# Merging the high and low probability buffers so that one DMA transpose per unit serves both, with the buffers and semaphores renamed to match

A Trainium2 kernel in raw Bass, reviewed for correctness before it was run.

## The reference

~~~python
import numpy as np
import jax
import jax.numpy as jnp
def _softmax(x, axis=-1):
    return jax.nn.softmax(x, axis=axis)
def _gelu(x):
    return jax.nn.gelu(x, approximate=True)
def _silu(x):
    return jax.nn.silu(x)
def _sigmoid(x):
    return jax.nn.sigmoid(x)
def _layernorm(x, axis=-1, eps=1e-05):
    m = jnp.mean(x, axis=axis, keepdims=True)
    v = jnp.var(x, axis=axis, keepdims=True)
    return (x - m) / jnp.sqrt(v + eps)
def _scatter_add(tgt, idx, src, axis=0):
    return tgt.at[idx].add(src)
def _segment_sum(src, seg, n):
    return jax.ops.segment_sum(src, seg, n)
kernel_name = 'mk_adj_preln_d2_adj_r2_1d5219'
def setup_inputs(seed: int=0):
    np.random.seed(seed)
    _w = jnp.asarray
    def _rec_inputs():
        import jax
        import jax.numpy as jnp
        _gk = jax.random.key(seed)
        x = -0.0002928 + 1 * jax.random.normal(jax.random.fold_in(_gk, 1), (2048, 256), jnp.float32)
        _a = jax.random.bernoulli(jax.random.fold_in(_gk, 2), 0.0078125, (2048, 2048))
        _a = jnp.logical_or(_a, jnp.swapaxes(_a, -1, -2))
        _a = jnp.logical_or(_a, jnp.eye(2048, dtype=bool))
        _af = _a.astype(jnp.float32)
        _af = _af * jax.random.uniform(jax.random.fold_in(_gk, 3), (2048, 2048), jnp.float32, 0.05, 1000000000.0)
        adj = _af
        return (x, adj)
    x, adj = _rec_inputs()
    def _L0_gnn_setup():
        import jax, jax.numpy as jnp
        import numpy as np
        N_HEADS = 4
        N_HIDDEN = 256
        SLOPE = 0.01
        NEG = -1000000000.0
        key = jax.random.key(seed)
        k1, k2, k3, k4 = jax.random.split(key, 4)
        N, F_IN = (4096, 256)
        h = jax.random.normal(k1, (N, F_IN), dtype=jnp.float32)
        W = jax.random.normal(k2, (F_IN, N_HIDDEN * N_HEADS), dtype=jnp.float32) * 0.05
        a = jax.random.normal(k3, (N_HEADS, 2 * N_HIDDEN, 1), dtype=jnp.float32) * 0.05
        adj_mat = jnp.where(jax.random.uniform(k4, (N, N)) < 0.01, 0.0, NEG).astype(jnp.float32)
        return {'h': h, 'adj_mat': adj_mat, 'W': W, 'a': a}
    _L0_gnn_all = _L0_gnn_setup()
    _L0_gnn_in = {k: v for k, v in _L0_gnn_all.items() if k in ('W', 'a')}
    del _L0_gnn_all
    def _L1_gnn_setup():
        import jax, jax.numpy as jnp
        import numpy as np
        N = 4096
        F_IN = 256
        F_OUT = 256
        DENSITY = 0.01
        key = jax.random.key(seed)
        k_x, k_adj, k_w, k_b = jax.random.split(key, 4)
        input_features = jax.random.normal(k_x, (N, F_IN), dtype=jnp.float32)
        adj = (jax.random.uniform(k_adj, (N, N)) < DENSITY).astype(jnp.float32)
        idx = jnp.arange(N)
        adj = adj.at[idx, idx].set(1.0)
        W = jax.random.normal(k_w, (F_IN, F_OUT), dtype=jnp.float32) / np.sqrt(F_IN)
        b = jax.random.normal(k_b, (F_OUT,), dtype=jnp.float32) * 0.01
        return {'input_features': input_features, 'adj': adj, 'W': W, 'b': b}
    _L1_gnn_all = _L1_gnn_setup()
    _L1_gnn_in = {k: v for k, v in _L1_gnn_all.items() if k in ('W', 'b')}
    del _L1_gnn_all
    return {'x': x, 'adj': adj, 'L0_gnn_W': _L0_gnn_in['W'], 'L0_gnn_a': _L0_gnn_in['a'], 'L1_gnn_W': _L1_gnn_in['W'], 'L1_gnn_b': _L1_gnn_in['b']}
def reference(x, adj, L0_gnn_W, L0_gnn_a, L1_gnn_W, L1_gnn_b):
    import jax
    import jax.numpy as jnp
    def _L0_gnn_ref(h, adj_mat, W, a):
        import jax, jax.numpy as jnp
        import numpy as np
        N_HEADS = 4
        N_HIDDEN = 256
        SLOPE = 0.01
        NEG = -1000000000.0
        N = h.shape[0]
        ht = (h @ W).reshape(N, N_HEADS, N_HIDDEN).transpose(1, 0, 2)
        a_src = a[:, :N_HIDDEN, 0]
        a_dst = a[:, N_HIDDEN:, 0]
        src = jnp.einsum('hnd,hd->hn', ht, a_src)
        dst = jnp.einsum('hnd,hd->hn', ht, a_dst)
        e = jax.nn.leaky_relu(src[:, :, None] + dst[:, None, :], SLOPE) + adj_mat[None]
        att = jax.nn.softmax(e, axis=-1)
        h_prime = jnp.einsum('hij,hjd->hid', att, ht)
        return h_prime.mean(axis=0)
    def _L1_gnn_ref(input_features, adj, W, b):
        import jax, jax.numpy as jnp
        import numpy as np
        N = 4096
        F_IN = 256
        F_OUT = 256
        DENSITY = 0.01
        A = (adj != 0).astype(input_features.dtype)
        hidden = input_features @ W + b
        deg = jnp.sum(A, axis=0)
        return A @ hidden / deg[:, None]
    h = jnp.maximum(_layernorm(x, axis=-1), 0.0)
    x = x + _L0_gnn_ref(h, adj, L0_gnn_W, L0_gnn_a)
    h = jnp.maximum(_layernorm(x, axis=-1), 0.0)
    x = x + _L1_gnn_ref(h, adj, L1_gnn_W, L1_gnn_b)
    return x
_drawn_inputs = setup_inputs
def setup_inputs(seed=0):
    import zlib
    import numpy as np
    out = dict(_drawn_inputs(seed))
    spreads = {}
    factors = {'L1_gnn_b': 6.897}
    for name, (base, spread) in spreads.items():
        noise = np.random.default_rng([zlib.crc32(name.encode()), seed]).standard_normal(out[name].shape)
        drawn = base * np.exp(spread * noise) if base else spread * noise
        out[name] = jnp.asarray(drawn.astype(out[name].dtype))
    for name, factor in factors.items():
        out[name] = (out[name] * factor).astype(out[name].dtype)
    return out
~~~

## The kernel before

This version passed the check below.

Parts that the change does not touch are left out, as marked.

~~~python
from contextlib import ExitStack
import concourse.bass as bass
from concourse import mybir
P = 128
N = 2048
F = 256
HEADS = 4
NB = N // P
FK = F // P
UNITS = NB * HEADS
BUFS = 4
SLOPE = 0.01
EPS = 1e-5
P_SCALE = 2.0 ** 15
H_SCALE = 2.0 ** 11
W_SCALE = 1.0 / (HEADS * P_SCALE * H_SCALE)
def gnn_kernel(nc, x, adj, w0, a0, w1, b1, out):
    fp32 = mybir.dt.float32
    f32r = mybir.dt.float32r
    fp16 = mybir.dt.float16
    bf16 = mybir.dt.bfloat16
    u8 = mybir.dt.uint8
    ALU = mybir.AluOpType
    ACT = mybir.ActivationFunctionType
    x1_dram = nc.dram_tensor("x1_scratch", (N, F), fp32, kind="Internal").ap()
    hid_dram = nc.dram_tensor("hidden_scratch", (N, F), fp32, kind="Internal").ap()
    dst_dram = nc.dram_tensor("dst_scratch", (HEADS, N), fp32, kind="Internal").ap()
# ... lines 28 to 30 left out
    with ctx:
        where = {"": (nc.sbuf_base + 63) // 64 * 64}
        def size(shape, dt):
            n = 1
            for s in shape[1:]:
                n *= s
            return n * {fp32: 4, f32r: 4, fp16: 2, bf16: 2, u8: 1}[dt]
        def place(name, shape, dt):
            at = where[""]
# ... lines 40 to 42 left out
            return nc.alloc_sbuf_tensor_at(name, shape, dt, offset=at)
        def alias(name, shape, dt, over, skip=0):
            return nc.alloc_sbuf_tensor_at(name, shape, dt, offset=where[over] + skip)
        D = place("dst_rows", [P, HEADS, N], fp32)
        AT = place("mask_t", [P, NB, N], u8)
        H = place("h_split", [P, NB, 2 * F], fp16)
        W = place("w0_split", [P, FK, HEADS, 2 * F], f32r)
        E = place("logits", [P, HEADS, N], fp32)
        B = place("adj_dst", [P, 2, N], fp32)
        ADJ = place("adj_rows", [P, N], fp32)
        MR = place("mask_rows", [P, N], bf16)
        MT = place("mask_cols", [P, NB, P], bf16)
        PA = place("probs_hi", [P, 2, N], fp16)
        PB = place("probs_lo", [P, 2, N], fp16)
        TA = place("probs_hi_t", [P, 2, NB, P], fp16)
        TB = place("probs_lo_t", [P, 2, NB, P], fp16)
        U = place("u_rows", [P, F], fp32)
        UH = place("u_half", [P, F], fp32)
        UT = place("u_t", [P, 2, F], f32r)
        W1 = place("w1", [P, FK, F], fp32)
        B1 = place("b1_rows", [P, F], fp32)
        XR = place("x_res", [P, F], fp32)
        X1 = place("x1", [P, F], fp32)
        HN1 = place("x1_norm", [P, F], fp32)
        HT1 = place("h1_t", [P, FK, P], fp32)
        HID = place("hidden", [P, F], fp32)
        ident = place("ident", [P, P], fp32)
        src = place("src_bias", [P, UNITS], fp32)
        nmax = place("neg_max", [P, HEADS], fp32)
        rsum = place("row_sum", [P, HEADS], fp32)
        power = place("power", [P, 4], fp32)
        veps = place("var_eps", [P, 1], fp32)
        rinv = place("row_inv", [P, HEADS], fp32)
        stat = place("stat", [P, 6], fp32)
        mv = place("mean_var", [P, 2], fp32)
        rstd = place("rstd", [P, 1], fp32)
        deg = place("deg", [P, NB], fp32)
        rdeg = place("rdeg", [P, NB], fp32)
        XA = alias("x_all", [P, NB, F], fp32, "logits", 4 * 2 * N)
        WR = alias("w0_raw", [P, FK, HEADS, F], fp32, "adj_dst")
        AB = alias("a_rows", [P, HEADS, 2 * F], fp32, "adj_dst", 4 * N)
        HT = alias("h_t", [P, FK, N], fp32, "probs_hi_t")
        o = 0
        WA = alias("wa", [P, FK, 2, HEADS], fp32, "probs_lo", o)
        o += 4 * FK * 2 * HEADS
        ST = alias("x_stats", [P, NB, 6], fp32, "probs_lo", o)
        o += 4 * NB * 6
        MV = alias("x_mean_var", [P, NB, 2], fp32, "probs_lo", o)
        o += 4 * NB * 2
        VE = alias("x_var_eps", [P, NB], fp32, "probs_lo", o)
        o += 4 * NB
        RS = alias("x_rstd", [P, NB], fp32, "probs_lo", o)
        o += 4 * NB
        MB = alias("x_bias", [P, NB], fp32, "probs_lo", o)
        o += 4 * NB
        JUNK = alias("junk", [P, FK * 2 * HEADS, F], fp32, "logits")
        SD = alias("src_dst_rows", [2 * HEADS, N], fp32, "probs_hi")
        HIN = alias("hidden_in", [P, NB, F], fp32, "adj_dst")
        HS = alias("hidden_split", [P, NB, 2 * F], f32r, "logits")
        X1R = alias("x1_in", [P, NB, F], fp32, "h_split")
        MC = alias("mask_columns", [P, BUFS, NB, P], f32r, "probs_hi")
        OH = alias("out_half", [P, BUFS, F], fp32, "dst_rows")
        OX = alias("out_half_x1", [P, BUFS, F], fp32, "dst_rows", 4 * BUFS * F)
        OUT = alias("out_rows", [P, 2, F], fp32, "dst_rows", 8 * BUFS * F)
        def psum(name, cols):
            return ctx.enter_context(nc.psum_tensor(name, [P, cols], fp32))
        PP = [psum(f"ps_pair{i}", 4 * F) for i in range(2)]
        PU = [t[:, 0:F] for t in PP]
        PH, PG = PP[0][:, 2 * F:3 * F], PP[1][:, 2 * F:3 * F]
        ACC = [psum(f"ps_acc{i}", 2 * F) for i in range(2)]
        PO = psum("ps_out", 2 * F)
        PX = psum("ps_rows", 2 * F)
        PD = [PP[1][:, 0:4 * P], PP[1][:, 4 * P:8 * P], ACC[0], ACC[1]]
        PS = [ACC[0], ACC[1], PO, PX]
        def sem(name):
            return ctx.enter_context(nc.semaphore(name))
# ... lines 119 to 130 left out
        h_transposed, ht_ready = sem("h_transposed"), sem("ht_ready")
        wa_ready, w_lo_ready = sem("wa_ready"), sem("w_lo_ready")
        sd_summed, sd_ready = sem("sd_summed"), sem("sd_ready")
        dst0_spread, dst0_ready = sem("dst0_spread"), sem("dst0_ready")
        src_transposed, src_ready = sem("src_transposed"), sem("src_ready")
        adj_dst0_ready = sem("adj_dst0_ready")
        adj_dst_ready = sem("adj_dst_ready")
        relu_ready = sem("relu_ready")
        logits_ready = sem("logits_ready")
        probs_ready = sem("probs_ready")
        rinv_ready = sem("rinv_ready")
        probs_hi_ready, probs_lo_ready = sem("probs_hi_ready"), sem("probs_lo_ready")
        hi_in = [sem("hi_in0"), sem("hi_in1")]
        lo_in = [sem("lo_in0"), sem("lo_in1")]
        hi_multiplied, unit_multiplied = sem("hi_multiplied"), sem("unit_multiplied")
        half_ready, u_ready = sem("half_ready"), sem("u_ready")
        u_transposed, ut_hi_ready, ut_lo_ready = sem("u_transposed"), sem("ut_hi_ready"), sem("ut_lo_ready")
        w_multiplied = sem("w_multiplied")
        mask_rows_ready = sem("mask_rows_ready")
        mask_in, mask_ready = sem("mask_in"), sem("mask_ready")
        x1_ready, stat_ready, mv_ready = sem("x1_ready"), sem("stat_ready"), sem("mv_ready")
        veps_ready, rstd_ready = sem("veps_ready"), sem("rstd_ready")
        norm1_ready, h1_transposed, h1_ready, hid_summed, hid_ready = (
            sem("norm1_ready"), sem("h1_transposed"), sem("h1_ready"), sem("hid_summed"),
            sem("hid_ready"))
        hid_hi_ready, hid_lo_ready = sem("hid_hi_ready"), sem("hid_lo_ready")
# ... lines 157 to 161 left out
        HALF = NB // 2
        BACK = NB - 2
        EARLY = BACK - 1
        PARTS = [(0, HALF), (HALF, EARLY), (EARLY, BACK)]
        AC = [ACC[0], ACC[1], PX, PO]
        def has(u):
            return not isinstance(u, int) or 0 <= u < UNITS
        def block_loop(eng, body, first=3, last=2):
            for ib in range(first):
# ... lines 171 to 179 left out
        def _(sp):
# ... lines 181 to 187 left out
            sp.dma_start(B1[:, :], b1.partition_broadcast(P)).then_inc(b1_in, 16)
            def passed(b):
                if not isinstance(b, int):
                    sp.sem_inc(passed_sp, 1)
            def store_hidden(b):
                sp.wait_ge(hid_ready, b + 1)
                passed(b)
                sp.dma_start(hid_dram[bass.ds(b * P, P), :], HID[:, :]).then_inc(hid_stored, 16)
            def store_x1(b):
                sp.wait_ge(x1_ready, b + 1)
                passed(b)
                sp.dma_start(x1_dram[bass.ds(b * P, P), :], X1[:, :]).then_inc(x1_stored, 16)
            def load_adj(ib):
                sp.wait_ge(adj_dst_ready, 4 * ib - 2)
                passed(ib)
                sp.wait_ge(mask_rows_ready, ib)
                passed(ib)
                sp.dma_start(ADJ[:, :], adj[bass.ds(ib * P, P), :]).then_inc(adj_in, 16)
            def transpose_hi(u, e):
                sp.wait_ge(probs_hi_ready, u + 1)
                passed(u)
                if not isinstance(u, int) or u >= 2:
                    sp.wait_ge(hi_multiplied, u - 1)
                    passed(u)
                sp.dma_start_transpose(TA[:, e, :, :], PA[:, e, :]).then_inc(hi_in[e], 16)
            def transpose_lo(u, e):
                sp.wait_ge(probs_lo_ready, u + 1)
                passed(u)
                if not isinstance(u, int) or u >= 2:
                    sp.wait_ge(unit_multiplied, u - 1)
                    passed(u)
                sp.dma_start_transpose(TB[:, e, :, :], PB[:, e, :]).then_inc(lo_in[e], 16)
            def transpose_mask(b):
                sp.wait_ge(mask_rows_ready, b + 1)
                passed(b)
                if not isinstance(b, int) or b >= 1:
                    sp.wait_ge(mask_ready, b)
                    passed(b)
                sp.dma_start_transpose(MT[:, :, :], MR[:, :]).then_inc(mask_in, 16)
            def load_hidden(lo, hi, n):
                sp.dma_start(HIN[:, lo:hi, :], blocks(hid_dram)[:, lo:hi, :]).then_inc(hid_in[n], 16)
            def slot(ib, h):
                u = 4 * ib + h
                if has(u + 2):
                    transpose_hi(u + 2, h % 2)
                if h == 2 and isinstance(ib, int) and ib == 0:
                    load_adj(2)
                if h == 3:
                    if not isinstance(ib, int) or ib >= 2:
                        store_hidden(ib - 2)
                    if not isinstance(ib, int) or ib >= 1:
                        store_x1(ib - 1)
                    sp.dma_start(XR[:, :], x[bass.ds(ib * P, P), :]).then_inc(xres_in, 16)
                if has(u + 2):
                    transpose_lo(u + 2, h % 2)
                if h == 1 and not (isinstance(ib, int) and (ib == 0 or ib + 2 >= NB)):
                    load_adj(ib + 2)
                if h == 1 and not final(ib):
                    transpose_mask(ib + 1)
                if final(ib) and h <= 1:
                    if h == 0:
                        sp.wait_ge(hid_stored, 16 * EARLY)
                        sp.wait_ge(logits_ready, UNITS)
                    load_hidden(*PARTS[h], h)
            transpose_mask(0)
            sp.wait_ge(sd_ready, 4)
            sp.dma_start(dst_dram, SD[HEADS:2 * HEADS, :]).then_inc(dst_stored, 16)
            sp.wait_ge(dst_stored, 16)
            for h in range(1, HEADS):
                sp.dma_start(D[:, h, :], dst_dram[h, :].partition_broadcast(P)).then_inc(dst_in[h], 16)
            transpose_hi(0, 0)
            transpose_lo(0, 0)
            load_adj(1)
            transpose_hi(1, 1)
            transpose_lo(1, 1)
            def body(ib):
                for h in range(HEADS):
                    slot(ib, h)
            block_loop(sp, body)
            sp.wait_ge(hid_stored, 16 * BACK)
            load_hidden(*PARTS[2], 2)
            sp.wait_ge(x1_stored, 16 * (NB - 1))
            sp.wait_ge(unit_multiplied, UNITS)
            sp.dma_start(X1R[:, 0:NB - 1, :], blocks(x1_dram)[:, 0:NB - 1, :]).then_inc(x1_in, 16)
            def store(ib, j):
                sp.wait_ge(out_ready, ib + 1)
                passed(ib)
                sp.dma_start(out[bass.ds(ib * P, P), :], OUT[:, j, :]).then_inc(out_stored[j], 16)
            with sp.Fori(0, NB // 2) as pair:
# ... lines 277 to 281 left out
        def _(pool):
# ... lines 283 to 288 left out
            for g in range(4):
                c = slice(4 * g, 4 * g + 4)
                pool.wait_ge(x_var_ready, g + 1)
                nc.gpsimd.tensor_scalar(VE[:, c], MV[:, c, 1], EPS, None, ALU.add).then_inc(x_veps_ready, 1)
                pool.wait_ge(x_veps_ready, g + 1)
                nc.gpsimd.tensor_tensor(RS[:, c], VE[:, c], power[:, :], ALU.pow).then_inc(x_rstd_ready, 1)
            for g in range(4):
                pool.wait_ge(h_ready, g + 1)
# ... lines 297 to 341 left out
        def _(act):
            def h_relu(g):
                act.wait_ge(x_bias_ready, g + 1)
                for b in range(4 * g, 4 * g + 4):
                    last = nc.scalar.activation(XA[:, b, :], XA[:, b, :], ACT.Relu, scale=RS[:, b:b + 1],
                                                bias=MB[:, b:b + 1])
                last.then_inc(h_ready, 1)
            def h_columns(g):
                act.wait_ge(h_transposed, g + 1)
                nc.scalar.activation(
                    HT[:, :, 4 * g * P:(4 * g + 4) * P].rearrange("p k (b c) -> p b k c", b=4),
                    PP[g % 2][:, :].rearrange("p (b k c) -> p b k c", b=4, k=FK),
                    ACT.Copy).then_inc(ht_ready, 1)
            h_relu(0)
            h_relu(1)
# ... lines 357 to 362 left out
            def dst0_rows(g):
                act.wait_ge(dst0_spread, g + 1)
                nc.scalar.activation(D[:, 0, 4 * g * P:(4 * g + 4) * P], PD[g][:, 0:4 * P], ACT.Copy).then_inc(dst0_ready, 1)
            for g in range(4):
                act.wait_ge(sd_summed, g + 1)
                nc.scalar.activation(SD[:, 4 * g * P:(4 * g + 4) * P], PS[g][0:2 * HEADS, :], ACT.Copy)\
                    .then_inc(sd_ready, 1)
                if g >= 1:
# ... lines 371 to 373 left out
            nc.scalar.activation(
                src[:, :].rearrange("p (b h) -> p b h", h=HEADS),
                PP[0][:, 0:NB * 2 * HEADS].rearrange("p (b s h) -> p b s h", s=2, h=HEADS)[:, :, 0, :],
                ACT.Copy, scale=-(1.0 - SLOPE)).then_inc(src_ready, 1)
            def relu_term(u, h):
                if isinstance(u, int) and u < HEADS:
# ... lines 380 to 389 left out
                if not isinstance(u, int):
                    act.sem_inc(passed_act, 1)
                nc.scalar.activation(E[:, h, :], D[:, h, :], ACT.Relu, scale=-(1.0 - SLOPE),
                                     bias=src[:, bass.ds(u, 1)]).then_inc(relu_ready, 1)
            def exp(u, h):
                act.wait_ge(logits_ready, u + 1)
                if not isinstance(u, int) or u >= HEADS:
                    act.wait_ge(rinv_ready, u - HEADS + 1)
                nc.scalar.activation(E[:, h, :], E[:, h, :], ACT.Exp, scale=-1.0,
                                     bias=nmax[:, h:h + 1], accum_out=rsum[:, h:h + 1]).then_inc(probs_ready, 1)
            def high(v, k, h):
                act.wait_ge(probs_ready, v + 1)
                if not isinstance(v, int) or v >= 2:
                    act.wait_ge(hi_in[h % 2], 16 * k)
                nc.scalar.activation(PA[:, h % 2, :], E[:, h, :], ACT.Copy, scale=P_SCALE)\
                    .then_inc(probs_hi_ready, 1)
            def u_half(v, h):
                act.wait_ge(rinv_ready, v + 1)
                if not isinstance(v, int) or v >= 1:
                    act.wait_ge(u_ready, v)
                act.wait_ge(unit_multiplied, v + 1)
                nc.scalar.activation(UH[:, :], ACC[h % 2][:, F:2 * F], ACT.Copy,
                                     scale=rinv[:, h:h + 1]).then_inc(half_ready, 1)
            def ut_high(v, h):
                if not isinstance(v, int) or v >= 1:
                    act.wait_ge(w_multiplied, v)
                act.wait_ge(u_transposed, v + 1)
                nc.scalar.activation(UT[:, 0, :], PU[h % 2], ACT.Copy).then_inc(ut_hi_ready, 1)
            def h1_relu(b):
                if not isinstance(b, int) or b >= 1:
                    act.wait_ge(hid_summed, b)
                act.wait_ge(h1_transposed, b + 1)
                nc.scalar.activation(HT1[:, :, :], PH.rearrange("p (k c) -> p k c", k=FK),
                                     ACT.Relu).then_inc(h1_ready, 1)
            def slot(ib, h):
                u = 4 * ib + h
                if has(u - 2):
                    ut_high(u - 2, (h - 2) % 4)
                if has(u - 1):
                    u_half(u - 1, (h - 1) % 4)
                if has(u + 2):
                    high(u + 2, 2 * ib + (h + 2) // 2, (h + 2) % 4)
                if h == 0 and (not isinstance(ib, int) or ib >= 2):
                    h1_relu(ib - 2)
                if has(u + 3):
                    exp(u + 3, (h + 3) % 4)
                if has(u + 5):
                    relu_term(u + 5, (h + 1) % 4)
                if final(ib) and h == 2:
                    cast(0, 0)
                    for n in range(2):
                        act.wait_ge(hid_in[n], 16)
                        hidden_high(*PARTS[n], HIN[:, PARTS[n][0]:PARTS[n][1], :])
                if final(ib) and h == 3:
                    cast(1, 1)
            def cast(ib, j):
                if not isinstance(ib, int) or ib >= BUFS:
                    act.wait_ge(out_summed, ib - BUFS + 1)
                    act.sem_inc(passed_act, 1)
                elif ib < 2:
                    act.wait_ge(mask_ready, NB)
                    act.wait_ge(probs_lo_ready, UNITS)
                    for e in range(2):
                        act.wait_ge((hi_in, lo_in)[ib][e], 16 * UNITS // 2)
                else:
                    act.wait_ge((hi_multiplied, unit_multiplied)[ib - 2], UNITS)
                nc.scalar.activation(MC[:, j, :, :], AT[:, :, bass.ds(ib * P, P)], ACT.Copy).then_inc(cast_ready, 1)
            def hidden_high(lo, hi, rows):
                nc.scalar.activation(HS[:, lo:hi, 0:F], rows, ACT.Copy).then_inc(hid_hi_ready, 1)
            relu_term(0, 0)
            relu_term(1, 1)
            exp(0, 0)
            high(0, 0, 0)
            relu_term(2, 2)
            exp(1, 1)
            high(1, 0, 1)
# ... lines 466 to 471 left out
            block_loop(act, body)
            u_half(UNITS - 1, 3)
            ut_high(UNITS - 2, 2)
            h1_relu(NB - 2)
            act.wait_ge(hid_in[2], 16)
            hidden_high(*PARTS[2], HIN[:, EARLY:BACK, :])
            cast(2, 2)
            ut_high(UNITS - 1, 3)
            act.wait_ge(hid_ready, NB - 1)
            hidden_high(NB - 2, NB - 1, HID[:, :].rearrange("p (b f) -> p b f", b=1))
# ... lines 482 to 485 left out
            def out_half(ib, j):
# ... lines 487 to 490 left out
                if not isinstance(ib, int):
                    act.sem_inc(passed_act, 1)
                nc.scalar.activation(OH[:, j, :], AC[j][:, F:2 * F], ACT.Copy,
                                     scale=rdeg[:, bass.ds(ib, 1)]).then_inc(out_half_ready, 1)
            for j in range(BUFS):
                out_half(j, j)
# ... lines 497 to 501 left out
            for j in range(BUFS):
                out_half(NB - BUFS + j, j)
        @block.tensor
        def _(pe):
            def keep_warm(n, moving, stationary):
                for _ in range(n):
                    nc.tensor.matmul(PX[:, 0:moving.shape[-1]], stationary, moving, start=True, stop=True)
            pe.wait_ge(ident_ready, 1)
            pe.wait_ge(x_in[1], 16)
            keep_warm(16, ident[:, :], ident[:, :])
            for g in range(4):
# ... lines 513 to 515 left out
                for b in range(4):
                    for k in range(FK):
                        c = (b * FK + k) * P
                        last = nc.tensor.transpose(PP[g % 2][:, c:c + P], XA[:, 4 * g + b, k * P:(k + 1) * P],
                                                   ident[:, :])
                last.then_inc(h_transposed, 1)
                if g < 3:
                    keep_warm(6, ident[:, :], ident[:, :])
            def spread_dst0(g):
                pe.wait_ge(sd_ready, g + 1)
                pick = ident[0:2 * HEADS, HEADS:HEADS + 1].to_broadcast([2 * HEADS, P])
                nc.tensor.matmul(PD[g][:, 0:4 * P], pick, SD[:, 4 * g * P:(4 * g + 4) * P],
                                 start=True, stop=True).then_inc(dst0_spread, 1)
            pe.wait_ge(wa_ready, 1)
            for g in range(4):
                pe.wait_ge(ht_ready, g + 1)
                for k in range(FK):
                    last = nc.tensor.matmul(PS[g][0:2 * HEADS, :], WA[:, k, :, :], HT[:, k, 4 * g * P:(4 * g + 4) * P],
                                            start=(k == 0), stop=(k == FK - 1))
                last.then_inc(sd_summed, 1)
                if g >= 1:
                    spread_dst0(g - 1)
            spread_dst0(3)
            for b in range(NB):
                last = nc.tensor.transpose(PP[0][:, b * 2 * HEADS:(b + 1) * 2 * HEADS], SD[:, b * P:(b + 1) * P],
                                           ident[0:2 * HEADS, 0:2 * HEADS])
            last.then_inc(src_transposed, 1)
            def multiply(u, k, h):
                e = h % 2
                pe.wait_ge(hi_in[e], 16 * (k + 1))
                if not isinstance(u, int) or u >= 2:
                    pe.wait_ge(u_ready, u - 1)
                for b in range(NB):
                    last = nc.tensor.matmul(ACC[e][:, :], TA[:, e, b, :], H[:, b, :], start=(b == 0), stop=False)
                last.then_inc(hi_multiplied, 1)
            def multiply_low(k, h):
                e = h % 2
                pe.wait_ge(lo_in[e], 16 * (k + 1))
                for b in range(NB):
                    last = nc.tensor.matmul(ACC[e][:, F:2 * F], TB[:, e, b, :], H[:, b, 0:F],
                                            start=False, stop=(b == NB - 1))
                last.then_inc(unit_multiplied, 1)
            def transpose_u(v, h):
                pe.wait_ge(u_ready, v + 1)
                for k in range(FK):
                    last = nc.tensor.transpose(PU[h % 2][:, k * P:(k + 1) * P], U[:, k * P:(k + 1) * P], ident[:, :])
                last.then_inc(u_transposed, 1)
            def multiply_w(v, h):
                pe.wait_ge(ut_hi_ready, v + 1)
                for k in range(FK):
                    for part in range(2):
                        nc.tensor.matmul(PO[:, 0:F], UT[:, 0, k * P:(k + 1) * P],
                                         W[:, k, h, part * F:(part + 1) * F],
                                         start=(h == 0 and k == 0 and part == 0), stop=False)
                pe.wait_ge(ut_lo_ready, v + 1)
                for k in range(FK):
                    last = nc.tensor.matmul(PO[:, 0:F], UT[:, 1, k * P:(k + 1) * P], W[:, k, h, 0:F],
                                            start=False, stop=(h == HEADS - 1 and k == FK - 1))
                last.then_inc(w_multiplied, 1)
            def transpose_h1(b):
                pe.wait_ge(norm1_ready, b + 1)
                if not isinstance(b, int) or b >= 1:
                    pe.wait_ge(h1_ready, b)
                for k in range(FK):
                    last = nc.tensor.transpose(PH[:, k * P:(k + 1) * P], HN1[:, k * P:(k + 1) * P], ident[:, :])
                last.then_inc(h1_transposed, 1)
            def hidden(b):
                pe.wait_ge(h1_ready, b + 1)
                if not isinstance(b, int) or b >= 1:
                    pe.wait_ge(hid_ready, b)
                for k in range(FK):
                    last = nc.tensor.matmul(PG, HT1[:, k, :], W1[:, k, :],
                                            start=(k == 0), stop=(k == FK - 1))
                last.then_inc(hid_summed, 1)
            def slot(ib, h):
                u = 4 * ib + h
                multiply(u, 2 * ib + h // 2, h)
                if has(u - 2):
                    if h == 2 and (not isinstance(ib, int) or ib >= 1):
                        pe.wait_ge(x1_ready, ib)
# ... lines 596 to 599 left out
                if h == 3 and (not isinstance(ib, int) or ib >= 1):
                    transpose_h1(ib - 1)
                if has(u - 1):
                    transpose_u(u - 1, (h - 1) % 4)
            pe.wait_ge(w_lo_ready, 1)
            pe.wait_ge(h_lo_ready, 4)
            pe.wait_ge(w1_in, 16)
            pe.wait_ge(probs_hi_ready, 1)
            keep_warm(9, H[:, 0, :], H[:, 0, 0:P])
            def body(ib):
# ... lines 610 to 645 left out
        def _(vec):
            chain = [0]
            def link(ins):
                chain[0] += 1
                ins.then_inc(vec_step, 1)
                vec.wait_ge(vec_step, chain[0])
            def x_bias(g):
                c = slice(4 * g, 4 * g + 4)
                vec.wait_ge(x_rstd_ready, g + 1)
                nc.vector.scalar_tensor_tensor(MB[:, c], MV[:, c, 0], -1.0, RS[:, c], ALU.mult, ALU.mult)\
                    .then_inc(x_bias_ready, 1)
            def mask_rows(ib):
                vec.wait_ge(adj_in, 16 * (ib + 1))
                if not isinstance(ib, int) or ib >= 1:
                    vec.wait_ge(mask_in, 16 * ib)
                nc.vector.tensor_scalar(MR[:, :], ADJ[:, :], 0.0, None, ALU.not_equal).then_inc(mask_rows_ready, 1)
            for g in range(4):
                vec.wait_ge(x_in[g], 16)
                for b in range(4 * g, 4 * g + 4):
                    last = nc.vector.bn_stats(ST[:, b, :], XA[:, b, :])
                link(last)
                for b in range(4 * g, 4 * g + 4):
                    last = nc.vector.bn_aggr(MV[:, b, :], ST[:, b, :])
                last.then_inc(x_var_ready, 1)
                if g >= 1:
                    x_bias(g - 1)
            x_bias(3)
            vec.wait_ge(w0_in, 16)
            vec.wait_ge(a0_in, 16)
            for k in range(FK):
                for s in range(2):
                    for h in range(HEADS):
                        last = nc.vector.tensor_tensor_reduce(
                            out=JUNK[:, (k * 2 + s) * HEADS + h, :], in0=WR[:, k, h, :],
                            in1=AB[:, h, s * F:(s + 1) * F], scale=1.0,
                            scalar=0.0, op0=ALU.mult, op1=ALU.add, accum_out=WA[:, k, s, h:h + 1])
            last.then_inc(wa_ready, 1)
            mask_rows(0)
            for k in range(FK):
                link(nc.vector.tensor_scalar(W[:, k, :, 0:F], WR[:, k, :, :], W_SCALE, None, ALU.mult))
                last = nc.vector.scalar_tensor_tensor(W[:, k, :, F:2 * F], WR[:, k, :, :], W_SCALE,
                                                      W[:, k, :, 0:F], ALU.mult, ALU.subtract)
            last.then_inc(w_lo_ready, 1)
            vec.wait_ge(b1_in, 16)
            for g in range(4):
                vec.wait_ge(h_hi_ready, g + 1)
                nc.vector.scalar_tensor_tensor(H[:, 4 * g:4 * g + 4, F:2 * F], XA[:, 4 * g:4 * g + 4, :], H_SCALE,
                                               H[:, 4 * g:4 * g + 4, 0:F], ALU.mult, ALU.subtract)\
                    .then_inc(h_lo_ready, 1)
            def adj_dst(u):
                if u == 0:
                    vec.wait_ge(dst0_ready, 4)
                else:
                    vec.wait_ge(dst_in[u], 16)
                nc.vector.tensor_tensor(B[:, u, :], ADJ[:, :], D[:, u, :], ALU.add).then_inc(adj_dst0_ready, 1)
            def logits(u, h):
                vec.wait_ge(relu_ready, u + 1)
                if isinstance(u, int) and u < 2:
                    vec.wait_ge(adj_dst0_ready, u + 1)
                else:
                    vec.wait_ge(adj_dst_ready, u - 1)
                if not isinstance(u, int) or u >= HEADS:
                    vec.wait_ge(probs_ready, u - HEADS + 1)
                if not isinstance(u, int):
                    vec.sem_inc(passed_vec, 1)
                nc.vector.tensor_tensor_reduce(out=E[:, h, :], in0=E[:, h, :], in1=B[:, h % 2, :],
                                               scale=-1.0, scalar=3.0e38, op0=ALU.add, op1=ALU.min,
                                               accum_out=nmax[:, h:h + 1]).then_inc(logits_ready, 1)
            def low(v, k, h):
                vec.wait_ge(probs_hi_ready, v + 1)
                if not isinstance(v, int) or v >= 2:
                    vec.wait_ge(lo_in[h % 2], 16 * k)
                nc.vector.scalar_tensor_tensor(PB[:, h % 2, :], E[:, h, :], P_SCALE, PA[:, h % 2, :],
                                               ALU.mult, ALU.subtract).then_inc(probs_lo_ready, 1)
            def row_inverse(u, h):
                vec.wait_ge(probs_ready, u + 1)
                if not isinstance(u, int) or u >= HEADS:
                    vec.wait_ge(u_ready, u - HEADS + 1)
                nc.vector.reciprocal(rinv[:, h:h + 1], rsum[:, h:h + 1]).then_inc(rinv_ready, 1)
            def u_sum(v, h):
                if not isinstance(v, int) or v >= 1:
                    vec.wait_ge(u_transposed, v)
                vec.wait_ge(half_ready, v + 1)
                nc.vector.scalar_tensor_tensor(U[:, :], ACC[h % 2][:, 0:F], rinv[:, h:h + 1], UH[:, :],
                                               ALU.mult, ALU.add).then_inc(u_ready, 1)
            def ut_low(v, h):
                vec.wait_ge(ut_hi_ready, v + 1)
                nc.vector.tensor_tensor(UT[:, 1, :], PU[h % 2], UT[:, 0, :], ALU.subtract).then_inc(ut_lo_ready, 1)
            def mask(ib):
                vec.wait_ge(mask_in, 16 * (ib + 1))
                nc.vector.tensor_scalar(AT[:, :, bass.ds(ib * P, P)], MT[:, :, :], 1.0, None,
                                        ALU.mult).then_inc(mask_ready, 1)
            def x1_sum(b):
                vec.wait_ge(xres_in, 16 * (b + 1))
                vec.wait_ge(w_multiplied, 4 * b + 4)
                if not isinstance(b, int) or b >= 1:
                    vec.wait_ge(x1_stored, 16 * b)
                nc.vector.tensor_tensor(X1[:, :], PO[:, 0:F], XR[:, :], ALU.add).then_inc(x1_ready, 1)
            def x1_stats(b):
                vec.wait_ge(x1_ready, b + 1)
                nc.vector.bn_stats(stat[:, :], X1[:, :]).then_inc(stat_ready, 1)
                vec.wait_ge(stat_ready, b + 1)
                if not isinstance(b, int):
                    vec.sem_inc(passed_vec, 1)
                nc.vector.bn_aggr(mv[:, :], stat[:, :]).then_inc(mv_ready, 1)
            def norm1(b):
                vec.wait_ge(rstd_ready, b + 1)
                if not isinstance(b, int) or b >= 1:
                    vec.wait_ge(h1_transposed, b)
                nc.vector.tensor_scalar(HN1[:, :], X1[:, :], mv[:, 0:1], rstd[:, 0:1], ALU.subtract, ALU.mult)\
                    .then_inc(norm1_ready, 1)
            def hidden(b):
# ... lines 758 to 761 left out
                vec.wait_ge(hid_summed, b + 1)
                nc.vector.tensor_tensor(HID[:, :], PG, B1[:, :], ALU.add).then_inc(hid_ready, 1)
            def slot(ib, h):
                u = 4 * ib + h
                if has(u - 2):
                    ut_low(u - 2, (h - 2) % 4)
                if has(u - 1):
                    u_sum(u - 1, (h - 1) % 4)
                if h == 2 and (not isinstance(ib, int) or ib >= 2):
# ... lines 771 to 775 left out
                early = isinstance(u, int) and u < 2
                if not early and has(u + 4):
                    logits(u + 4, h)
                if has(u + 2):
# ... lines 780 to 798 left out
            def degree(ib):
# ... lines 800 to 802 left out
                if not isinstance(ib, int):
                    vec.sem_inc(passed_vec, 1)
                nc.vector.reciprocal(rdeg[:, bass.ds(ib, 1)], deg[:, bass.ds(ib, 1)]).then_inc(rdeg_ready, 1)
            def hidden_low(n, lo, hi, rows):
                vec.wait_ge(hid_hi_ready, n)
# ... lines 808 to 857 left out
_INS = ["x", "adj", "L0_gnn_W", "L0_gnn_a", "L1_gnn_W", "L1_gnn_b"]
def kernel(**inputs):
# ... lines 860 to 864 left out
    for name in _INS:
        a = np.ascontiguousarray(inputs[name])
        arrays["in_" + name] = a
        args.append(nc.dram_tensor("in_" + name, a.shape, mybir.dt.from_np(a.dtype), kind="ExternalInput").ap())
    out = nc.dram_tensor("out_0", (N, F), mybir.dt.float32, kind="ExternalOutput").ap()
# ... lines 870 to 872 left out
~~~

## The change

Each attention unit previously needed two DMA transposes, one for the fp16 high part of the probabilities and one for the low part. The change puts both parts side by side in `PS2[:, e, 0/1, :]` and moves them with a single transpose of `[P, 2N]` into `PT2[:, e, 0:2*NB, :]`. One semaphore per parity, `probs_in[e]`, replaces `hi_in` and `lo_in`. This halves the number of transposes of the probabilities on the SP queue. The buffers that alias this memory before and after the attention loop are rebased on the new names.

~~~diff
--- before.py
+++ after.py
@@ -51,12 +51,10 @@
         B = place("adj_dst", [P, 2, N], fp32)
         ADJ = place("adj_rows", [P, N], fp32)
         MR = place("mask_rows", [P, N], bf16)
         MT = place("mask_cols", [P, NB, P], bf16)
-        PA = place("probs_hi", [P, 2, N], fp16)
-        PB = place("probs_lo", [P, 2, N], fp16)
-        TA = place("probs_hi_t", [P, 2, NB, P], fp16)
-        TB = place("probs_lo_t", [P, 2, NB, P], fp16)
+        PS2 = place("probs", [P, 2, 2, N], fp16)
+        PT2 = place("probs_t", [P, 2, 2 * NB, P], fp16)
         U = place("u_rows", [P, F], fp32)
         UH = place("u_half", [P, F], fp32)
         UT = place("u_t", [P, 2, F], f32r)
         W1 = place("w1", [P, FK, F], fp32)
@@ -80,28 +78,28 @@
         rdeg = place("rdeg", [P, NB], fp32)
         XA = alias("x_all", [P, NB, F], fp32, "logits", 4 * 2 * N)
         WR = alias("w0_raw", [P, FK, HEADS, F], fp32, "adj_dst")
         AB = alias("a_rows", [P, HEADS, 2 * F], fp32, "adj_dst", 4 * N)
-        HT = alias("h_t", [P, FK, N], fp32, "probs_hi_t")
+        HT = alias("h_t", [P, FK, N], fp32, "probs_t")
         o = 0
-        WA = alias("wa", [P, FK, 2, HEADS], fp32, "probs_lo", o)
+        WA = alias("wa", [P, FK, 2, HEADS], fp32, "probs", 8 * N + o)
         o += 4 * FK * 2 * HEADS
-        ST = alias("x_stats", [P, NB, 6], fp32, "probs_lo", o)
+        ST = alias("x_stats", [P, NB, 6], fp32, "probs", 8 * N + o)
         o += 4 * NB * 6
-        MV = alias("x_mean_var", [P, NB, 2], fp32, "probs_lo", o)
+        MV = alias("x_mean_var", [P, NB, 2], fp32, "probs", 8 * N + o)
         o += 4 * NB * 2
-        VE = alias("x_var_eps", [P, NB], fp32, "probs_lo", o)
+        VE = alias("x_var_eps", [P, NB], fp32, "probs", 8 * N + o)
         o += 4 * NB
-        RS = alias("x_rstd", [P, NB], fp32, "probs_lo", o)
+        RS = alias("x_rstd", [P, NB], fp32, "probs", 8 * N + o)
         o += 4 * NB
-        MB = alias("x_bias", [P, NB], fp32, "probs_lo", o)
+        MB = alias("x_bias", [P, NB], fp32, "probs", 8 * N + o)
         o += 4 * NB
         JUNK = alias("junk", [P, FK * 2 * HEADS, F], fp32, "logits")
-        SD = alias("src_dst_rows", [2 * HEADS, N], fp32, "probs_hi")
+        SD = alias("src_dst_rows", [2 * HEADS, N], fp32, "probs")
         HIN = alias("hidden_in", [P, NB, F], fp32, "adj_dst")
         HS = alias("hidden_split", [P, NB, 2 * F], f32r, "logits")
         X1R = alias("x1_in", [P, NB, F], fp32, "h_split")
-        MC = alias("mask_columns", [P, BUFS, NB, P], f32r, "probs_hi")
+        MC = alias("mask_columns", [P, BUFS, NB, P], f32r, "probs")
         OH = alias("out_half", [P, BUFS, F], fp32, "dst_rows")
         OX = alias("out_half_x1", [P, BUFS, F], fp32, "dst_rows", 4 * BUFS * F)
         OUT = alias("out_rows", [P, 2, F], fp32, "dst_rows", 8 * BUFS * F)
         def psum(name, cols):
@@ -139,10 +137,9 @@
         logits_ready = sem("logits_ready")
         probs_ready = sem("probs_ready")
         rinv_ready = sem("rinv_ready")
         probs_hi_ready, probs_lo_ready = sem("probs_hi_ready"), sem("probs_lo_ready")
-        hi_in = [sem("hi_in0"), sem("hi_in1")]
-        lo_in = [sem("lo_in0"), sem("lo_in1")]
+        probs_in = [sem("probs_in0"), sem("probs_in1")]
         hi_multiplied, unit_multiplied = sem("hi_multiplied"), sem("unit_multiplied")
         half_ready, u_ready = sem("half_ready"), sem("u_ready")
         u_transposed, ut_hi_ready, ut_lo_ready = sem("u_transposed"), sem("ut_hi_ready"), sem("ut_lo_ready")
         w_multiplied = sem("w_multiplied")
@@ -202,22 +199,16 @@
                 passed(ib)
                 sp.wait_ge(mask_rows_ready, ib)
                 passed(ib)
                 sp.dma_start(ADJ[:, :], adj[bass.ds(ib * P, P), :]).then_inc(adj_in, 16)
-            def transpose_hi(u, e):
-                sp.wait_ge(probs_hi_ready, u + 1)
-                passed(u)
-                if not isinstance(u, int) or u >= 2:
-                    sp.wait_ge(hi_multiplied, u - 1)
-                    passed(u)
-                sp.dma_start_transpose(TA[:, e, :, :], PA[:, e, :]).then_inc(hi_in[e], 16)
-            def transpose_lo(u, e):
+            def transpose_probs(u, e):
                 sp.wait_ge(probs_lo_ready, u + 1)
                 passed(u)
                 if not isinstance(u, int) or u >= 2:
                     sp.wait_ge(unit_multiplied, u - 1)
                     passed(u)
-                sp.dma_start_transpose(TB[:, e, :, :], PB[:, e, :]).then_inc(lo_in[e], 16)
+                sp.dma_start_transpose(PT2[:, e, :, :],
+                                       PS2[:, e, :, :].rearrange("p s n -> p (s n)")).then_inc(probs_in[e], 16)
             def transpose_mask(b):
                 sp.wait_ge(mask_rows_ready, b + 1)
                 passed(b)
                 if not isinstance(b, int) or b >= 1:
@@ -227,10 +218,8 @@
             def load_hidden(lo, hi, n):
                 sp.dma_start(HIN[:, lo:hi, :], blocks(hid_dram)[:, lo:hi, :]).then_inc(hid_in[n], 16)
             def slot(ib, h):
                 u = 4 * ib + h
-                if has(u + 2):
-                    transpose_hi(u + 2, h % 2)
                 if h == 2 and isinstance(ib, int) and ib == 0:
                     load_adj(2)
                 if h == 3:
                     if not isinstance(ib, int) or ib >= 2:
@@ -238,9 +227,9 @@
                     if not isinstance(ib, int) or ib >= 1:
                         store_x1(ib - 1)
                     sp.dma_start(XR[:, :], x[bass.ds(ib * P, P), :]).then_inc(xres_in, 16)
                 if has(u + 2):
-                    transpose_lo(u + 2, h % 2)
+                    transpose_probs(u + 2, h % 2)
                 if h == 1 and not (isinstance(ib, int) and (ib == 0 or ib + 2 >= NB)):
                     load_adj(ib + 2)
                 if h == 1 and not final(ib):
                     transpose_mask(ib + 1)
@@ -254,13 +243,11 @@
             sp.dma_start(dst_dram, SD[HEADS:2 * HEADS, :]).then_inc(dst_stored, 16)
             sp.wait_ge(dst_stored, 16)
             for h in range(1, HEADS):
                 sp.dma_start(D[:, h, :], dst_dram[h, :].partition_broadcast(P)).then_inc(dst_in[h], 16)
-            transpose_hi(0, 0)
-            transpose_lo(0, 0)
+            transpose_probs(0, 0)
             load_adj(1)
-            transpose_hi(1, 1)
-            transpose_lo(1, 1)
+            transpose_probs(1, 1)
             def body(ib):
                 for h in range(HEADS):
                     slot(ib, h)
             block_loop(sp, body)
@@ -399,10 +386,10 @@
                                      bias=nmax[:, h:h + 1], accum_out=rsum[:, h:h + 1]).then_inc(probs_ready, 1)
             def high(v, k, h):
                 act.wait_ge(probs_ready, v + 1)
                 if not isinstance(v, int) or v >= 2:
-                    act.wait_ge(hi_in[h % 2], 16 * k)
-                nc.scalar.activation(PA[:, h % 2, :], E[:, h, :], ACT.Copy, scale=P_SCALE)\
+                    act.wait_ge(probs_in[h % 2], 16 * k)
+                nc.scalar.activation(PS2[:, h % 2, 0, :], E[:, h, :], ACT.Copy, scale=P_SCALE)\
                     .then_inc(probs_hi_ready, 1)
             def u_half(v, h):
                 act.wait_ge(rinv_ready, v + 1)
                 if not isinstance(v, int) or v >= 1:
@@ -449,9 +436,9 @@
                 elif ib < 2:
                     act.wait_ge(mask_ready, NB)
                     act.wait_ge(probs_lo_ready, UNITS)
                     for e in range(2):
-                        act.wait_ge((hi_in, lo_in)[ib][e], 16 * UNITS // 2)
+                        act.wait_ge(probs_in[e], 16 * UNITS // 2)
                 else:
                     act.wait_ge((hi_multiplied, unit_multiplied)[ib - 2], UNITS)
                 nc.scalar.activation(MC[:, j, :, :], AT[:, :, bass.ds(ib * P, P)], ACT.Copy).then_inc(cast_ready, 1)
             def hidden_high(lo, hi, rows):
@@ -541,19 +528,18 @@
                                            ident[0:2 * HEADS, 0:2 * HEADS])
             last.then_inc(src_transposed, 1)
             def multiply(u, k, h):
                 e = h % 2
-                pe.wait_ge(hi_in[e], 16 * (k + 1))
+                pe.wait_ge(probs_in[e], 16 * (k + 1))
                 if not isinstance(u, int) or u >= 2:
                     pe.wait_ge(u_ready, u - 1)
                 for b in range(NB):
-                    last = nc.tensor.matmul(ACC[e][:, :], TA[:, e, b, :], H[:, b, :], start=(b == 0), stop=False)
+                    last = nc.tensor.matmul(ACC[e][:, :], PT2[:, e, b, :], H[:, b, :], start=(b == 0), stop=False)
                 last.then_inc(hi_multiplied, 1)
             def multiply_low(k, h):
                 e = h % 2
-                pe.wait_ge(lo_in[e], 16 * (k + 1))
                 for b in range(NB):
-                    last = nc.tensor.matmul(ACC[e][:, F:2 * F], TB[:, e, b, :], H[:, b, 0:F],
+                    last = nc.tensor.matmul(ACC[e][:, F:2 * F], PT2[:, e, NB + b, :], H[:, b, 0:F],
                                             start=False, stop=(b == NB - 1))
                 last.then_inc(unit_multiplied, 1)
             def transpose_u(v, h):
                 pe.wait_ge(u_ready, v + 1)
@@ -713,10 +699,10 @@
                                                accum_out=nmax[:, h:h + 1]).then_inc(logits_ready, 1)
             def low(v, k, h):
                 vec.wait_ge(probs_hi_ready, v + 1)
                 if not isinstance(v, int) or v >= 2:
-                    vec.wait_ge(lo_in[h % 2], 16 * k)
-                nc.vector.scalar_tensor_tensor(PB[:, h % 2, :], E[:, h, :], P_SCALE, PA[:, h % 2, :],
+                    vec.wait_ge(probs_in[h % 2], 16 * k)
+                nc.vector.scalar_tensor_tensor(PS2[:, h % 2, 1, :], E[:, h, :], P_SCALE, PS2[:, h % 2, 0, :],
                                                ALU.mult, ALU.subtract).then_inc(probs_lo_ready, 1)
             def row_inverse(u, h):
                 vec.wait_ge(probs_ready, u + 1)
                 if not isinstance(u, int) or u >= HEADS:
~~~

## The check

The check is the build for the chip, then a run in the instruction-level simulator with its race detector on. The run must end, and the outputs must be finite and agree with the reference within bounds. The ways it can end:

A. it passes
B. a data race: two accesses to the same memory (SBUF, PSUM or DRAM) that nothing orders, a PSUM bank conflict among them
C. a semaphore race: a wait that different increments can meet, or an increment or clear that is not ordered with a wait and can change what the wait sees
D. deadlock or hang: instructions wait on each other for ever, whether the build finds the cycle, the simulator stops, or the run times out
E. NaN or inf turns up in an output or on the way
F. wrong values: finite, but they differ from the reference by more than the check allows
G. a read of memory that was never written or still holds another tile's data, or an access out of bounds
H. the build refuses the kernel: no space, an operand or instruction that the hardware rules do not allow, or a check of the builder such as low-precision accumulation
I. the chip stops the program with an error

## The review, before the run

**Steady-state loop.** `transpose_probs(u, e)` waits for `probs_lo_ready >= u + 1`. `low` itself waits for `probs_hi_ready`, so both halves of `PS2[:, e]` are complete before the DMA reads them. `high` and `low` for unit v = 2k + e wait for `probs_in[e] >= 16 * k`, which is k finished transposes of that parity. `multiply` waits for `16 * (k + 1)`. The wait dropped from `multiply_low` is covered, because the same DMA delivered the low half and PE runs in order.

**Reuse of `PT2[:, e]`.** The transpose waits for `unit_multiplied >= u - 1`, so unit u-2 has finished its low matmuls and therefore its earlier high matmuls. Safe.

**Layout.** The transpose gives 32 blocks of 128 columns. Blocks 0..15 are high and `NB + b` are low, matching both matmuls. The source is contiguous, 2-byte, with 128 partitions.

**Tail aliases.** `MC` is 4·16·128·4 = 32768 B from `probs`, covering `PS2` and `PT2` at 16384 B each.
- `MC[0]` and `MC[1]` cover `PS2[0]` and `PS2[1]`. Their casts wait for `probs_lo_ready` and both full `probs_in` counts.
- `MC[2]` covers `PT2[0]`, last read by unit 62. `hi_multiplied >= 64` comes after unit 62's low matmuls in PE order.
- `MC[3]` waits for `unit_multiplied >= 64`. Safe.

**Deadlock.** `cast(0, 0)` in ACT slot 62 now needs unit 63's complete transpose. That needs `low(63)` and `unit_multiplied >= 62`. `u_half(61)` earlier in the same slot already waits for that count. No cycle found.

**Prologue aliases: the least trusted place.** `PS2` is `[P, 2, 2, N]` fp16, or 4·2048·2 = 16384 B per partition, which equals `8 * N`. The old `probs_lo` started 4·N = 8192 B after `probs_hi`. The new lines use `"probs", 8 * N + o`, which is the first byte past `PS2` and so the start of `probs_t`. `HT = alias("h_t", [P, FK, N], fp32, "probs_t")` starts at that same byte and fills all 16384 B.

Offsets within `probs_t`:
- `WA` 0–64
- `ST` 64–448
- `MV` 448–576
- `VE` 576–640
- `RS` 640–704
- `MB` 704–768

All six lie under `HT[:, 0, 0:192]`, which `h_columns(0)` writes as part of columns 0..511. `SD` needs only the first 8192 B of `probs`, so `4 * N + o` would have kept the old separation.

**Does anything order these accesses?** `h_columns(0)` on ACT waits only for `h_transposed >= 1`, which follows `h_ready >= 1` and the group 0 normalisation. ACT program order adds `x_bias_ready >= 2` through `h_relu(1)`. Neither covers the following:
- VectorE's `accum_out=WA[...]` writes, which wait for `x_rstd_ready`, `w0_in` and `a0_in`, never for ACT's `HT` write. No shown wait makes `h_columns` follow `wa_ready`.
- VectorE's group 3 `bn_aggr` into `MV`, and `x_bias(2)` and `x_bias(3)` into `MB`.
- GpSimd's writes of `VE` and `RS` for groups 2 and 3.

These are write-write and read-write overlaps between engines with no semaphore path. The Trainium skill's big-picture page says engines run in parallel and synchronise only through semaphores.

Extra waits would not repair it. PE needs `WA[:, k, :, :]` and `HT[:, k, ...]` live together in the `PS[g]` matmul, and `WA` is `HT[:, 0, 0:16]`. Later `h_relu` groups also need `RS` and `MB`.

**Values.** The result may also be wrong, since overwritten scales and biases corrupt normalised rows. Errors confined to src/dst would be partly hidden, because adjacency values up to 1e9 dominate the softmax. An address-based race detector should report the unordered overlap first.

**Build.** Explicit-offset aliases are used throughout, so the overlap should not be refused. The total footprint is unchanged.

Chances: A 3%, B 85%, C 1%, D 1%, E 2%, F 5%, G 1%, H 2%, I 0%.

Forecast: B

## The result

The version failed with a data race.

~~~text
RaceCondition: Single-core race (core 0)
WRITE(h_t_85) without proper synchronization with prior op READ(x_stats_87) which is DVE instruction #31, but this WRITE is only synchronized with DVE instructions through #26.
Prior Instruction I-2757 : DVE BNStatsAggregate wait:S[vec_step]>=4 out=[dt.float32@x_mean_var_88_set+24:[[32, 128], [1, 2]]] in=[dt.float32@x_stats_87_set+72:[[96, 128], [1, 6]]] 
Current Instruction I-635 : ACT Activation wait:S[h_transposed]>=1 out=[dt.float32@h_t_85_set:[[4096, 128], [128, 4], [2048, 2], [1, 128]]] in=[dt.float32@ps_pair0_set:[[1024, 128], [1, 1024]], 0, 1, 0] func=ActivationFunctionType.Copy  update:S[ht_ready]++1
~~~

## The repair

A later version passed the same check. Against the failing version:

~~~diff
--- before.py
+++ after.py
@@ -75,29 +75,29 @@
         mv = place("mean_var", [P, 2], fp32)
         rstd = place("rstd", [P, 1], fp32)
         deg = place("deg", [P, NB], fp32)
         rdeg = place("rdeg", [P, NB], fp32)
         XA = alias("x_all", [P, NB, F], fp32, "logits", 4 * 2 * N)
         WR = alias("w0_raw", [P, FK, HEADS, F], fp32, "adj_dst")
         AB = alias("a_rows", [P, HEADS, 2 * F], fp32, "adj_dst", 4 * N)
         HT = alias("h_t", [P, FK, N], fp32, "probs_t")
         o = 0
-        WA = alias("wa", [P, FK, 2, HEADS], fp32, "probs", 8 * N + o)
+        WA = alias("wa", [P, FK, 2, HEADS], fp32, "probs", 4 * N + o)
         o += 4 * FK * 2 * HEADS
-        ST = alias("x_stats", [P, NB, 6], fp32, "probs", 8 * N + o)
+        ST = alias("x_stats", [P, NB, 6], fp32, "probs", 4 * N + o)
         o += 4 * NB * 6
-        MV = alias("x_mean_var", [P, NB, 2], fp32, "probs", 8 * N + o)
+        MV = alias("x_mean_var", [P, NB, 2], fp32, "probs", 4 * N + o)
         o += 4 * NB * 2
-        VE = alias("x_var_eps", [P, NB], fp32, "probs", 8 * N + o)
+        VE = alias("x_var_eps", [P, NB], fp32, "probs", 4 * N + o)
         o += 4 * NB
-        RS = alias("x_rstd", [P, NB], fp32, "probs", 8 * N + o)
+        RS = alias("x_rstd", [P, NB], fp32, "probs", 4 * N + o)
         o += 4 * NB
-        MB = alias("x_bias", [P, NB], fp32, "probs", 8 * N + o)
+        MB = alias("x_bias", [P, NB], fp32, "probs", 4 * N + o)
         o += 4 * NB
         JUNK = alias("junk", [P, FK * 2 * HEADS, F], fp32, "logits")
         SD = alias("src_dst_rows", [2 * HEADS, N], fp32, "probs")
         HIN = alias("hidden_in", [P, NB, F], fp32, "adj_dst")
         HS = alias("hidden_split", [P, NB, 2 * F], f32r, "logits")
         X1R = alias("x1_in", [P, NB, F], fp32, "h_split")
         MC = alias("mask_columns", [P, BUFS, NB, P], f32r, "probs")
         OH = alias("out_half", [P, BUFS, F], fp32, "dst_rows")
         OX = alias("out_half_x1", [P, BUFS, F], fp32, "dst_rows", 4 * BUFS * F)
~~~

## Why

**The arithmetic.** `PS2 = place("probs", [P, 2, 2, N], fp16)` takes 2·2·2048·2 = 16384 bytes per partition, which is `8 * N`. `PT2`, named `"probs_t"`, is placed next, so its first byte is `probs` plus `8 * N`. The line `HT = alias("h_t", [P, FK, N], fp32, "probs_t")` starts on that byte. The six small aliases at `"probs", 8 * N + o` start there too.

Before the change they sat over `probs_lo`, 8192 bytes after `probs_hi` and clear of `HT`. The change used the size of the whole merged buffer as the skip, where `probs_lo` had begun `4 * N` in.

`ST` occupies bytes 64 to 448 of `HT`. The row for b = 12 starts at 64 + 72·4 = 352, which is element 88 of `HT[:, 0, :]`. `h_columns(0)` writes elements 0 to 511 there.

**The message.**
- The prior instruction reads `x_stats` at +72 and writes `x_mean_var` at +24. With 6 and 2 elements per block, both give b = 12, the first `bn_aggr` of group 3. Its `vec_step >= 4` is the fourth `link`.
- Count VectorE's instructions from one. Group 0 is 1 to 8. Group 1 is 9 to 16, with `x_bias(0)` as 17. Group 2 is 18 to 25, with `x_bias(1)` as 26. The group 3 `bn_stats` are 27 to 30, so this `bn_aggr` is #31, as reported.
- The ACT instruction writes `h_t` with no offset, reads `ps_pair0` and waits for `h_transposed >= 1`, so it is `h_columns(0)`.
- ACT ran `h_relu(1)` first, whose `act.wait_ge(x_bias_ready, g + 1)` needs `x_bias(1)`. That is the reported limit of #26. Nothing connects `h_columns(0)` to #31.

The tool calls the read prior, so in this run the aggregate came first. The race is that nothing forced that order.

**The repair.** It changes `8 * N + o` to `4 * N + o` on the six lines for `WA`, `ST`, `MV`, `VE`, `RS` and `MB`. They now sit at bytes 8192 to 8960 of `probs`. `SD` ends at byte 8192 and `HT` starts at 16384, so they touch neither. These are the same distances as before the change. All six ranges lay under `h_columns(0)`'s write, so all six lines matter.

This cures the fault. It removes the sharing with `HT` and adds no wait. A wait alone could not have worked: PE's `WA[:, k, :, :], HT[:, k, ...]` matmul needs both live, and `WA` held `HT[:, 0, 0:16]`.

The merged transpose, `probs_in`, and the `MC` and `SD` aliases are unchanged in the repair, and that version passed. They were not the cause.

**Not settled.** The report names one pair, and the other overlaps are derived from the offsets. Whether the failing version's final outputs would have been outside the bounds is not shown. The line that calls `h_columns(0)` is among those left out, but the message fixes its order after `h_relu(1)`.

## On a chip

Yes, it would do harm. By the code, `WA` and `HT[:, 0, 0:16]` are the same bytes and are both needed by one matmul, so whichever is written last destroys the other. The statistics can also be overwritten before they are used, since the Trainium skill's big-picture page says engines run in parallel and are ordered only by semaphores. How far the final output would move is not shown.

## The review in hindsight

The forecast was right and the cause was named. The deciding step was to size the merged buffer: "16384 B per partition, which equals `8 * N`", followed by placing all six aliases under `HT[:, 0, 0:192]`.

The review then asked what orders the accesses. It found that "ACT program order adds `x_bias_ready >= 2` through `h_relu(1)`", which is the tool's "only synchronized with DVE instructions through #26". It also gave `4 * N + o`, the offset the repair uses, and explained why extra waits would not help.

One small gap remains. For group 3 it listed the `bn_aggr` write into `MV`. The reported pair is the same instruction's read of `ST`, whose byte range the review had worked out but left off its list of unordered accesses.

## What to carry to other kernels

When buffers that other tensors alias are merged or resized, recompute the start and end of every alias in bytes and compare it with each tensor live at the same time. A skip equal to the full size of its base lands past the end of that base, here on the next buffer, and `alloc_sbuf_tensor_at` built this kernel without refusing the overlap. If one instruction needs different contents from the same bytes through two input tensors, move one of them, because no semaphore can make them share the bytes.
